# A change to a kernel

A Trainium2 kernel in raw Bass. Each change is traced through the code before it is run; then its result is given, and at the end why.

## The inputs

The reference program's inputs, by name, type and shape:

~~~text
x: float32 [3125, 64]
src: int32 [53125]
dst: int32 [53125]
edge_attr_64: float32 [53125, 64]
L0_gnn_W: float32 [64, 64]
L1_gnn_W_msg: float32 [2, 192, 128]
L1_gnn_b_msg: float32 [2, 128]
L1_gnn_W_ih: float32 [2, 128, 192]
L1_gnn_W_hh: float32 [2, 64, 192]
L1_gnn_b_ih: float32 [2, 192]
L1_gnn_b_hh: float32 [2, 192]
~~~

## The kernel

This version passes the check below. Parts that the changes do not touch are left out, as marked.

~~~python
from contextlib import ExitStack
import concourse.bass as bass
from concourse import mybir
N, H, E = 3125, 64, 53125
P = 125
NB = N // P
EC = E // P
GD, WIN = 5, 128
NG = N // GD
SD, SC = 25, 4
NS = N // SD
SWIN = SC * 128
XMAX2 = float(2 ** 30)
LO = 2048.0
# ... lines 15 to 33 stand in the diff
def build(nc, x, src, dst, e, w0, w_msg, b_msg, w_ih, w_hh, b_ih, b_hh, out):
    f32, f16, bf16, i32 = mybir.dt.float32, mybir.dt.float16, mybir.dt.bfloat16, mybir.dt.int32
    ALU, ACT = mybir.AluOpType, mybir.ActivationFunctionType
    ctx = ExitStack()
    with ctx:
        def sb(name, shape, dt=f32):
            return ctx.enter_context(nc.sbuf_tensor(name, shape, dt))
        def sem(name):
            return ctx.enter_context(nc.semaphore(name))
        big = sb("big", [128, (NB * N + 1) // 2])
# ... lines 44 to 50 stand in the diff
        loscale = sb("loscale", [128, 1])
        eps_col = sb("eps_col", [128, 1])
        w0t = sb("w0t", [128, H])
# ... lines 54 to 57 left out
        A3 = big[:, :].bitcast(f16)[:, 0:NB * N].rearrange("p (s d) -> p s d", s=NB)
        def carve(base):
            at = [0]
            def take(n, dt=f32):
                words = n if dt in (f32, i32) else (n + 1) // 2
                piece = base[:, at[0]:at[0] + words]
                at[0] += words
                assert at[0] <= base.shape[1], at[0]
# ... lines 66 to 80 stand in the diff
        H1 = take(NB * H).rearrange("p (b f) -> p b f", b=NB)
        agg = [take(TILE) for _ in range(2)]
        rz = take(4 * 2 * H).rearrange("p (b f) -> p b f", b=4)
        cand = take(4 * H).rearrange("p (b f) -> p b f", b=4)
        rest = take(4 * H).rearrange("p (b f) -> p b f", b=4)
# ... lines 86 to 93 stand in the diff
        dst_f, src_f = take(EC + 1), take(EC)
        q5, hi_f, tmp_f, key = take(EC), take(EC), take(EC), take(EC)
# ... lines 96 to 120 left out
        bias_f = [take(4 * H) for _ in range(2)]
        btmp = take(4 * H)
# ... lines 123 to 128 stand in the diff
        zero_st = take(2 * H)
# ... lines 130 to 132 left out
        wg_l = [take(H + 1) for _ in range(2)]
        maskm1 = take(N)
# ... lines 135 to 141 stand in the diff
        out3 = out.rearrange("(b p) f -> p b f", p=P)
        h_dram3 = h_dram.rearrange("(b p) f -> p b f", p=P)
        dst_in, src_in, x_in, w_in = sem("dst_in"), sem("src_in"), sem("x_in"), sem("w_in")
        consts = sem("consts")
        first_diag, first_row = sem("first_diag"), sem("first_row")
        rows_ready, found = sem("rows_ready"), sem("found")
        key_ready, key_out = sem("key_ready"), sem("key_out")
        ptrs_ready, kwin_in, ewin_in = sem("ptrs_ready"), sem("kwin_in"), sem("ewin_in")
        ewin_ready, win_t, est_t = sem("ewin_ready"), sem("win_t"), sem("est_t")
        stats_ready, stats_sum, flag_ready = sem("stats_ready"), sem("stats_sum"), sem("flag_ready")
        wt_ready, wt_copied, wp_ready, w_done = sem("wt_ready"), sem("wt_copied"), sem("wp_ready"), sem("w_done")
        dve_c, act_c, pool_c = sem("dve_c"), sem("act_c"), sem("pool_c")
        one_ready = sem("one_ready")
# ... lines 155 to 161 stand in the diff
        sweep_ready, agg_ready = sem("sweep_ready"), sem("agg_ready")
        gates_ready, gates_free = sem("gates_ready"), sem("gates_free")
        var_ready, std_ready = sem("var_ready"), sem("std_ready")
# ... lines 165 to 171 stand in the diff
        y_ready, out_done = sem("y_ready"), sem("out_done")
        gen_c, stage_in, gone_ready, gused = sem("gen_c"), sem("stage_in"), sem("gone_ready"), sem("gused")
        pass_zeroed, pass_done, sums_ready = sem("pass_zeroed"), sem("pass_done"), sem("sums_ready")
        gz_ready, hstore, idx_set, neg_ready = sem("gz_ready"), sem("hstore"), sem("idx_set"), sem("neg_ready")
        block = ctx.enter_context(nc.Block())
        @block.sync
        def _(sp):
            sp.dma_start(dst_i[0:P, 0:EC], dst.rearrange("(p c) -> p c", c=EC)).then_inc(dst_in, 16)
# ... lines 180 to 182 left out
            sp.dma_start(src_i[0:P, :], src.rearrange("(p c) -> p c", c=EC)).then_inc(src_in, 16)
            sp.dma_start(X0[0:P, :, :], x.rearrange("(b p) f -> p b f", p=P)).then_inc(x_in, 16)
            sp.wait_ge(key_ready, 1)
            sp.dma_start(key_dram.rearrange("(p c) -> p c", c=EC), key[0:P, :]).then_inc(key_out, 16)
            def load_windows(it, slots, wait):
# ... lines 188 to 207 stand in the diff
                with sp.Fori(0, EC) as c:
                    sp.wait_ge(gused, c + (EC + 1))
                    sp.dma_start(stage[0:P, H:2 * H], e3[:, bass.ds(c, 1), :].rearrange("p c f -> p (c f)")
                                 ).then_inc(estage_in, 16)
                for r, hbuf in ((1, X0), (2, H1)):
                    sp.wait_ge(h_ready, NT * r)
                    sp.dma_start(h_dram3, hbuf[0:P, :, :]).then_inc(hstore, 16)
# ... lines 215 to 225 left out
        def _(pool):
# ... lines 227 to 264 left out
            for j in range(5):
                pool.indirect_dma_start(out=kwin[0:P, j, :], out_offset=None, in_=key_rows,
                                        in_offset=bass.IndirectOffsetOnAxis(ap=ptr_i[0:P, j:j + 1], axis=0)
                                        ).then_inc(kwin_in, 16)
# ... lines 269 to 275 stand in the diff
                pool.memset(stage, 1.0).then_inc(pass_zeroed, 1)
# ... lines 277 to 294 left out
            with pool.If(bad_inputs == 0):
                for t in range(NT):
                    cols = slice(TILE * t, TILE * t + len(blocks_of(t)) * P)
# ... lines 298 to 303 left out
        def _(dve):
            ch = Chain(dve, dve_c)
            v = nc.vector
# ... lines 307 to 313 stand in the diff
            dve.wait_ge(first_row, 1)
# ... lines 315 to 317 left out
            ch.wait()
# ... lines 319 to 348 left out
            v.tensor_copy(estart_i[0:1, :], bank(3, NS, 1)).then_inc(estart_ready, 1)
            dve.wait_ge(ewin_in, 16)
            v.tensor_copy(ewin_f[0:P, :], ewin_i[0:P, :]).then_inc(ewin_ready, 1)
# ... lines 352 to 358 stand in the diff
            ch.done(v.tensor_tensor(hi_c, hi_i, gbase, ALU.subtract))
            v.tensor_copy(hi2, hi_c.unsqueeze(2).to_broadcast([128, NG, 2]))
# ... lines 361 to 374 left out
            for r in range(2):
# ... lines 376 to 393 left out
                ch.done(v.scalar_tensor_tensor(bsel[0:3, :], bpart[2][0:3, :], ident[0:3, 2:3], bsel[0:3, :], ALU.mult, ALU.add))
# ... lines 395 to 436 stand in the diff
                    ch.add(v.bn_stats(bst[0:P, i, :], y[0:P, b, :]))
                ch.wait()
                for i, b in enumerate(blocks_of(t)):
                    ch.add(v.bn_aggr(mv[0:P, b, :], bst[0:P, i, :]))
                ch.wait()
            def normalize(y, blks):
                for b in blks:
# ... lines 444 to 525 stand in the diff
                    dve.wait_ge(gused, c + (q * EC + 1))
                    v.tensor_scalar(one_n[0:P, :], iota_n[0:P, :], dst_f[0:P, bass.ds(c, 1)], None, ALU.is_equal
                                    ).then_inc(gone_ready, 1)
                dve.wait_ge(pass_done, q + 1)
                for t in range(NT):
                    w = len(blocks_of(t)) * P
                    ch.add(v.tensor_copy(sums[:, TILE * t:TILE * t + w], bank(t, w)))
                ch.wait()
                dve.sem_inc(sums_ready, 1)
            def neg_h(r):
                dve.wait_ge(he_ready, NT * (r + 1))
                ch.done(v.tensor_tensor(hneg[0:H, :], maskm1[0:H, :], HE[0:H, :], ALU.mult))
                v.tensor_copy(hneg[H:H + 1, :], maskm1[H:H + 1, :]).then_inc(neg_ready, 1)
# ... lines 539 to 564 left out
        def _(act):
# ... lines 566 to 577 left out
            for r in range(2):
# ... lines 579 to 647 stand in the diff
            with act.If(bad_inputs == 0):
# ... lines 649 to 652 left out
        def _(pe):
            mm = nc.tensor.matmul
# ... lines 655 to 657 left out
            for r in range(2):
                for k, c in enumerate((0, 2, 1, 1)):
                    ins = nc.tensor.transpose(bank(6 + r, 4 * H)[:, k * H:(k + 1) * H], wm_in[r][0:H, c, :],
# ... lines 661 to 669 left out
            for c in range(SC):
                ins = nc.tensor.transpose(bank(2)[:, c * NS:(c + 1) * NS],
# ... lines 672 to 674 left out
            mm(bank(3, 5, 1), ones[:, 0:1], stats, start=True, stop=True).then_inc(stats_sum, 1)
            pe.wait_ge(wt_copied, 2)
            for r in range(2):
                if r:
                    pe.wait_ge(w_done, 1)
                mm(bank(4)[:, 0:3 * H], wmt[r][:, 0:2 * H], wi_in[r], start=True, stop=True)
# ... lines 681 to 756 stand in the diff
                    if gen:
                        mm(PS[0:P, at, lo:lo + 4 * H], hneg[0:H + 1, b * P:(b + 1) * P], w_gen[r][0:H + 1, :],
# ... lines 759 to 765 stand in the diff
                for i, b in enumerate(blocks_of(t)):
# ... lines 767 to 806 stand in the diff
                    pe.wait_ge(sums_ready, q)
                if q > 2:
                    pe.wait_ge(he_ready, NT * (q - 2))
                    pe.wait_ge(gates_free, NT * (q - 2))
                    pe.wait_ge(neg_ready, 2 + q - 2)
                if q == 0:
                    pe.wait_ge(pass_zeroed, 2)
                tiles = [(t, len(blocks_of(t)) * P) for t in range(NT)]
                for t, w in tiles:
                    mm(bank(t, w), zero_st[0:P, :], iota_n[0:P, TILE * t:TILE * t + w], start=True, stop=False)
                with pe.Fori(0, EC) as c:
                    pe.wait_ge(gone_ready, c + (q * EC + 1))
                    if q == 1:
                        pe.wait_ge(estage_in, c * 16 + 16)
                    if q >= 2:
                        pe.wait_ge(stage_in, c * 16 + ((q - 2) * EC + 1) * 16)
                    for t, w in tiles:
                        ins = mm(bank(t, w), stage[0:P, :], one_n[0:P, TILE * t:TILE * t + w], start=False, stop=False)
                    ins.then_inc(gused, 1)
                for t, w in tiles:
                    ins = mm(bank(t, w), zero_st[0:P, :], iota_n[0:P, TILE * t:TILE * t + w], start=False, stop=True)
                ins.then_inc(pass_done, 1)
# ... lines 829 to 861 left out
~~~

## The check

Each version is built for the chip and then run in the instruction-level simulator with its race detector on. The run must end, and the outputs must be finite and agree with the reference within bounds. A version can fail by a data race, a semaphore race, a deadlock, NaN or inf, wrong values, a read of memory that it has not written, or a refusal by the build. The simulator fills memory that was never written with NaN and refuses most reads of bytes that still belong to an earlier tile.

## Change 1, to the kernel above

~~~diff
--- before.py
+++ after.py
@@ -15,19 +15,25 @@
 EPS = 1e-5
 TILE = 4 * P
 NT = 7
-UNITS = 3 + (NG + 3) // 4
-ITS = 15
+STEP = 2 * P
+ITS = N // STEP
+SG, SS, SU = STEP // GD, STEP // SD, 13
+LG, LS, LU = SG // 2, SS // 2, 7
+BATCHES = tuple((8 * i, 8 if i < 5 else 10) for i in range(6))
+UCREDIT = 6
+GC = 9
+UBANK = (0, 1, 2, 3, 6)
 KW = 126
 def blocks_of(t):
     return range(4 * t, min(4 * t + 4, NB))
 class Chain:
-    def __init__(self, eng, sem):
-        self.eng, self.sem, self.n = eng, sem, 0
+    def __init__(self, eng, sem, base=0):
+        self.eng, self.sem, self.n, self.base = eng, sem, 0, base
     def add(self, ins):
         self.n += 1
         ins.then_inc(self.sem, 1)
     def wait(self):
-        self.eng.wait_ge(self.sem, self.n)
+        self.eng.wait_ge(self.sem, self.base + self.n)
     def done(self, ins):
         self.add(ins)
         self.wait()
@@ -44,7 +50,7 @@
         HE = sb("HE", [128, N])
         rdeg = sb("rdeg", [128, N])
         X0 = sb("X0", [128, NB, H])
-        work = sb("work", [128, 7400])
+        work = sb("work", [128, 7760])
         ident = sb("ident", [128, 128])
         ones = sb("ones", [128, 128])
         onesb = sb("onesb", [128, 128], bf16)
@@ -66,15 +72,21 @@
                 return piece if dt == f32 else piece.bitcast(dt)[:, 0:n]
             return take
         take = carve(work)
+        xparts = take(NB * 2 * H, f16).rearrange("p (b f) -> p b f", b=NB)
         iota_k = take(128, bf16)
         iota_d = take(SD)
         lo2 = take(2 * NG, bf16).rearrange("p (g t) -> p g t", t=2)
         hi2 = take(2 * NG, bf16).rearrange("p (g t) -> p g t", t=2)
         ecode = take(SC * NS).rearrange("p (s c) -> p s c", c=SC)
-        one_lo = [take(10 * 128, bf16).rearrange("p (g k) -> p g k", g=10) for _ in range(2)]
-        one_hi = [take(10 * KW, bf16).rearrange("p (g k) -> p g k", g=10) for _ in range(2)]
-        one_e = take(8 * SC * SD).rearrange("p (s c d) -> p s c d", s=8, c=SC)
-        ering = take(8 * SC * H).rearrange("p (s c f) -> p s c f", s=8, c=SC)
+        more = carve(rdeg)
+        one_lo = [more(m * 128, bf16).rearrange("p (g k) -> p g k", g=m) for m in (8, 8, 10)]
+        one_hi = [t(m * KW, bf16).rearrange("p (g k) -> p g k", g=m) for t, m in ((more, 8), (more, 8), (take, 10))]
+        one_e_flat = take(SS * SC * SD)
+        one_e = one_e_flat.rearrange("p (c s d) -> p s c d", s=SS, c=SC)
+        ering = take(SS * SC * H).rearrange("p (s c f) -> p s c f", s=SS, c=SC)
+        gsum = more(STEP)
+        gmv, grstd, grn = more(4).rearrange("p (b s) -> p b s", b=2), more(2), more(2)
+        gbst = more(12).rearrange("p (b s) -> p b s", b=2)
         estart_i = take(NS, i32)
         take = carve(work)
         parts = [take(NB * 2 * H, f16).rearrange("p (b f) -> p b f", b=NB) for _ in range(2)]
@@ -86,8 +98,6 @@
         bst = take(6 * 4).rearrange("p (b s) -> p b s", b=4)
         mv = take(2 * NB).rearrange("p (b s) -> p b s", b=NB)
         rstd = take(NB)
-        rnode = take(NB)
-        rdiag = rz.rearrange("p b f -> p (b f)")[:, 0:TILE].rearrange("p (b c) -> p b c", c=P)
         take = carve(big)
         dst_i = take(EC + 1, i32)
         src_i = take(EC, i32)
@@ -123,6 +133,7 @@
         bpart = [take(4 * H, bf16) for _ in range(3)]
         bsel = take(4 * H)
         iota_n = take(N)
+        xrest = iota_n[:, 0:NB * H].rearrange("p (b f) -> p b f", b=NB)
         one_n = take(N)
         sums = take(N)
         stage = take(2 * H)
@@ -135,7 +146,7 @@
         PS = ctx.enter_context(nc.psum_tensor("PS", [128, 8, 512], f32))
         def bank(b, cols=512, rows=128, n=1):
             return PS[0:rows, b, 0:cols] if n == 1 else PS[0:rows, b:b + n, 0:cols]
-        one_eb = one_e.bitcast(bf16).rearrange("p s c (d t) -> p s c d t", t=2)
+        one_eb = one_e_flat.bitcast(bf16).rearrange("p (c n t) -> p c n t", c=SC, t=2)
         W_LOADS = 16 * (2 + 2 * (4 + 2 * 3))
         key_dram = nc.dram_tensor("key_scratch", [E], f32).ap()
         h_dram = nc.dram_tensor("h_scratch", [N, H], f32).ap()
@@ -155,7 +166,7 @@
         onee_ready = sem("onee_ready")
         unit_ready, unit_free = sem("unit_ready"), sem("unit_free")
         esum_ready, esum_free = sem("esum_ready"), sem("esum_free")
-        e_in = [sem(f"e_in{i}") for i in range(8)]
+        e_in = [sem(f"e_in{i}") for i in range(SS)]
         e_used = sem("e_used")
         estart_ready = sem("estart_ready")
         parts_ready = sem("parts_ready")
@@ -165,7 +176,11 @@
         rz_ready, cand_ready, tanh_ready = sem("rz_ready"), sem("cand_ready"), sem("tanh_ready")
         h_ready, rest_ready, rest_used = sem("h_ready"), sem("rest_ready"), sem("rest_used")
         ht_ready, he_ready = sem("ht_ready"), sem("he_ready")
-        esum_copied, deg_ready, rdiag_ready = sem("esum_copied"), sem("deg_ready"), sem("rdiag_ready")
+        xhigh_ready, xrest_ready = sem("xhigh_ready"), sem("xrest_ready")
+        esum_copied = sem("esum_copied")
+        gsum_ready, gsum_copied, gcn_ready, gcn_used = sem("gsum_ready"), sem("gsum_copied"), sem("gcn_ready"), sem("gcn_used")
+        gvar_ready, gstd_ready, gcn_c = sem("gvar_ready"), sem("gstd_ready"), sem("gcn_c")
+        gcn_ok = sem("gcn_ok")
         spread_ready, rdeg_ready, emean_ready = sem("spread_ready"), sem("rdeg_ready"), sem("emean_ready")
         idx_ok, estage_in = sem("idx_ok"), sem("estage_in")
         cand_used, w0t_ready = sem("cand_used"), sem("w0t_ready")
@@ -188,20 +203,20 @@
                 for k in range(0, slots, 4):
                     here = range(k, min(k + 4, slots))
                     _, starts = nc.values_load_multi_w_load_instructions(
-                        estart_i[0:1, bass.ds(it * 8 + k, len(here))], engines=[mybir.EngineType.SP],
+                        estart_i[0:1, bass.ds(it * SS + k, len(here))], engines=[mybir.EngineType.SP],
                         min_val=0, max_val=E - SWIN)
                     for s, at in zip(here, starts):
                         if wait:
-                            sp.wait_ge(e_used, it * 8 + (s - 7))
+                            sp.wait_ge(e_used, it * SS + (s + 1 - SS))
                         sp.dma_start(ering[:, s, :, :],
                                      e[bass.ds(at, SWIN), :].rearrange("(p c) f -> p c f", c=SC)
                                      ).then_inc(e_in[s], 16)
             def usual():
                 sp.wait_ge(estart_ready, 1)
-                load_windows(0, 8, False)
+                load_windows(0, SS, False)
                 with sp.Fori(1, ITS) as it:
-                    load_windows(it, 8, True)
-                load_windows(ITS, 5, True)
+                    load_windows(it, SS, True)
+                load_windows(ITS, LS, True)
             def general():
                 sp.wait_ge(gz_ready, 2)
                 e3 = e.rearrange("(p c) f -> p c f", c=EC)
@@ -269,7 +284,13 @@
             pool.indirect_dma_start(out=ewin_i[0:P, :], out_offset=None, in_=dst.rearrange("(n o) -> n o", o=1),
                                     in_offset=bass.IndirectOffsetOnAxis(ap=ptr_i[0:P, 5:6], axis=0)
                                     ).then_inc(ewin_in, 16)
+            pool.wait_ge(x_in, 16)
+            pool.tensor_copy(xparts[0:P, :, 0:H], X0[0:P, :, :]).then_inc(xhigh_ready, 1)
+            pool.wait_ge(xhigh_ready, 1)
+            nc.gpsimd.tensor_tensor(xrest[0:P, :, :], X0[0:P, :, :], xparts[0:P, :, 0:H], ALU.subtract
+                                    ).then_inc(xrest_ready, 1)
             def general():
+                pool.wait_ge(parts_ready, 1)
                 pool.iota(iota_n, pattern=[[1, N]], base=0, channel_multiplier=0,
                           allow_small_or_imprecise_dtypes=True).then_inc(gz_ready, 1)
                 pool.memset(zero_st, 0.0).then_inc(pass_zeroed, 1)
@@ -307,7 +328,7 @@
             MAGIC = 12582912.0
             dve.wait_ge(dst_in, 32)
             ch.done(v.tensor_copy(dst_f[0:P, :], dst_i[0:P, :]))
-            dve.wait_ge(consts, 19)
+            dve.wait_ge(consts, 20)
             v.tensor_scalar(diag[0:P, 0:P], ident[0:P, 0:P], dst_f[0:P, 0:1], None, ALU.mult).then_inc(first_diag, 1)
             ch.done(v.tensor_scalar(q5[0:P, :], dst_f[0:P, 0:EC], 0.2, -0.4, ALU.mult, ALU.add))
             ch.done(v.tensor_scalar(q5[0:P, :], q5[0:P, :], MAGIC, -MAGIC, ALU.add, ALU.add))
@@ -352,7 +373,7 @@
             dve.wait_ge(win_t, 1)
             ch.done(v.tensor_copy(key_i[:, 0:500], bank(0, 500)))
             ch.done(v.tensor_copy(key_i[:, 500:NG], bank(1, NG - 500)))
-            dve.wait_ge(consts, 21)
+            dve.wait_ge(consts, 22)
             ch.done(v.tensor_scalar(lo_i, key_i, 127, None, ALU.bitwise_and))
             ch.done(v.tensor_scalar(hi_i, key_i, 7, None, ALU.logical_shift_right))
             v.tensor_copy(lo2, lo_i.unsqueeze(2).to_broadcast([128, NG, 2]))
@@ -395,42 +416,79 @@
                 v.tensor_copy(bias3[r][0:3, :], bsel[0:3, :]).then_inc(w_done, 1)
             dve.wait_ge(w0t_ready, 1)
             v.tensor_scalar(w0t[:, :], bank(6, H), loscale[:, 0:1], None, ALU.mult).then_inc(w_done, 1)
-            def build_step(it, ng, ns):
+            def one_hots(it, i, ng):
+                first, size = BATCHES[i]
+                m = min(size, ng - first)
+                if m <= 0:
+                    return
+                dve.wait_ge(unit_ready, it * SU + (UCREDIT + (2 * (i - 2) if i > 2 else (-5, -3, 0)[i])))
+                for two, codes in ((one_lo[i % 3], lo2), (one_hi[i % 3], hi2)):
+                    v.tensor_tensor(
+                        two[:, 0:m, 0:KW].rearrange("p g (k t) -> p g k t", t=2),
+                        codes[:, bass.ds(it * SG + first, m), :].unsqueeze(2).to_broadcast([128, m, KW // 2, 2]),
+                        iota_k[:, 0:KW].rearrange("p (k t) -> p k t", t=2).unsqueeze(1).to_broadcast([128, m, KW // 2, 2]),
+                        ALU.is_equal).then_inc(one_ready, 1)
+            def one_es(it, ns):
                 dve.wait_ge(esum_ready, it + 1)
-                for k in range(0, ns, 4):
-                    m = min(4, ns - k)
-                    v.tensor_tensor(one_e[:, k:k + m, :, :],
-                                    ecode[:, bass.ds(it * 8 + k, m), :].unsqueeze(3).to_broadcast([128, m, SC, SD]),
-                                    iota_d.unsqueeze(1).unsqueeze(1).to_broadcast([128, m, SC, SD]),
+                for k in range(0, ns, 5):
+                    v.tensor_tensor(one_e[:, k:k + 5, :, :],
+                                    ecode[:, bass.ds(it * SS + k, 5), :].unsqueeze(3).to_broadcast([128, 5, SC, SD]),
+                                    iota_d.unsqueeze(1).unsqueeze(1).to_broadcast([128, 5, SC, SD]),
                                     ALU.is_equal).then_inc(onee_ready, 1)
-                for h in range((ng + 9) // 10):
-                    m = min(10, ng - 10 * h)
-                    dve.wait_ge(unit_ready, it * 10 + (1, 3, 6, 8)[h])
-                    for two, codes in ((one_lo[h % 2], lo2), (one_hi[h % 2], hi2)):
-                        v.tensor_tensor(
-                            two[:, 0:m, 0:KW].rearrange("p g (k t) -> p g k t", t=2),
-                            codes[:, bass.ds(it * 40 + 10 * h, m), :].unsqueeze(2).to_broadcast([128, m, KW // 2, 2]),
-                            iota_k[:, 0:KW].rearrange("p (k t) -> p k t", t=2).unsqueeze(1).to_broadcast([128, m, KW // 2, 2]),
-                            ALU.is_equal).then_inc(one_ready, 1)
-            def spread(t):
-                blks = blocks_of(t)
-                if t:
-                    dve.wait_ge(spread_ready, t)
-                v.tensor_tensor(rdiag[0:P, 0:len(blks), :], ident[0:P, 0:P].unsqueeze(1).to_broadcast([P, len(blks), P]),
-                                rnode[0:P, blks[0]:blks[-1] + 1].unsqueeze(2).to_broadcast([P, len(blks), P]),
-                                ALU.mult).then_inc(rdiag_ready, 1)
-            def mean(T, t, gen):
-                if T < NT and not gen:
+            def x_plus_gcn(i, nb, gc):
+                dve.wait_ge(gcn_ready, i + 1)
+                gc.done(v.reciprocal(grn[0:P, 0:nb], bank(4)[0:P, nb * H:nb * H + nb]))
+                for b in range(nb):
+                    xb = X0[0:P, bass.ds(i * 2 + b, 1), :].rearrange("p b f -> p (b f)")
+                    ins = v.scalar_tensor_tensor(xb, bank(4)[0:P, b * H:(b + 1) * H], grn[0:P, b:b + 1], xb,
+                                                 ALU.mult, ALU.add)
+                    if b < nb - 1:
+                        gc.add(ins)
+                ins.then_inc(gcn_used, 1)
+                gc.wait()
+                dve.wait_ge(gcn_used, i + 1)
+                dve.sem_inc(gcn_ok, 1)
+                for b in range(nb):
+                    gc.add(v.bn_stats(gbst[0:P, b, :], X0[0:P, bass.ds(i * 2 + b, 1), :].rearrange("p b f -> p (b f)")))
+                gc.wait()
+                dve.sem_inc(gcn_ok, 1)
+                for b in range(nb):
+                    gc.add(v.bn_aggr(gmv[0:P, b, :], gbst[0:P, b, :]))
+                gc.wait()
+                v.tensor_copy(grstd[0:P, 0:nb], gmv[0:P, 0:nb, 1]).then_inc(gvar_ready, 1)
+            def gcn_normalize(i, nb, gc):
+                dve.wait_ge(gstd_ready, i + 1)
+                gc.done(v.reciprocal(grstd[0:P, 0:nb], grstd[0:P, 0:nb]))
+                for b in range(nb):
+                    xb = X0[0:P, bass.ds(i * 2 + b, 1), :].rearrange("p b f -> p (b f)")
+                    gc.add(v.tensor_scalar(xb, xb, gmv[0:P, b, 0:1], grstd[0:P, b:b + 1], ALU.subtract, ALU.mult))
+                gc.wait()
+            def build_step(it, ng, ns, prev):
+                gc = Chain(dve, gcn_c, (it - 1) * GC) if prev else None
+                for i in range(6):
+                    one_hots(it, i, ng)
+                    if i == 1:
+                        one_es(it, ns)
+                    if i == 3 and prev:
+                        x_plus_gcn(it - 1, 2, gc)
+                    if i == 4 and prev:
+                        gcn_normalize(it - 1, 2, gc)
+            def one_over_degree(t):
+                w = len(blocks_of(t)) * P
+                dve.wait_ge(spread_ready, t + 1)
+                v.reciprocal(rdeg[:, TILE * t:TILE * t + w], bank(7, w)).then_inc(rdeg_ready, 1)
+            def mean(S, t, gen):
+                if S < NT and not gen:
                     dve.wait_ge(rdeg_ready, t + 1)
                 w = len(blocks_of(t)) * P
-                if T >= 2:
-                    dve.wait_ge(gates_ready, T - 1)
+                if S >= 2:
+                    dve.wait_ge(gates_ready, S - 1)
                 if gen:
                     from_ = sums[:, TILE * t:TILE * t + w]
                 else:
-                    dve.wait_ge(sweep_ready, T + 1)
-                    from_ = bank(T % 2, w)
-                v.tensor_tensor(agg[T % 2][:, 0:w], from_, rdeg[:, TILE * t:TILE * t + w], ALU.mult
+                    dve.wait_ge(sweep_ready, S + 1)
+                    from_ = bank(S % 2, w)
+                v.tensor_tensor(agg[S % 2][:, 0:w], from_, rdeg[:, TILE * t:TILE * t + w], ALU.mult
                                 ).then_inc(agg_ready, 1)
             def moments(y, t):
                 for i, b in enumerate(blocks_of(t)):
@@ -444,82 +502,83 @@
                     ch.add(v.tensor_scalar(y[0:P, b, :], y[0:P, b, :], mv[0:P, b, 0:1], rstd[0:P, b:b + 1],
                                            ALU.subtract, ALU.mult))
                 ch.wait()
-            def hand_over(T, h, t, gen):
+            def hand_over(k, h, t, gen):
+                T = NT * k + t
                 blks = blocks_of(t)
                 sl = slice(blks[0], blks[-1] + 1)
                 if gen:
                     dve.sem_inc(h_ready, 1)
                     return
-                p = parts[(T // NT + 1) % 2]
+                p = parts[k]
                 v.tensor_copy(p[0:P, sl, 0:H], h[0:P, sl, :]).then_inc(h_ready, 1)
                 dve.wait_ge(h_ready, T + 1)
                 if T >= 1:
                     dve.wait_ge(rest_used, T)
                 v.tensor_tensor(rest[0:P, 0:len(blks), :], h[0:P, sl, :], p[0:P, sl, 0:H], ALU.subtract
                                 ).then_inc(rest_ready, 1)
-            def gcn(t, gen):
-                T, blks = t, blocks_of(t)
+            def gcn(t):
+                blks = blocks_of(t)
                 n, sl = len(blks), slice(blks[0], blks[-1] + 1)
-                dve.wait_ge(gates_ready, T + 1)
+                dve.wait_ge(gates_ready, t + 1)
                 v.tensor_tensor(X0[0:P, sl, :], X0[0:P, sl, :],
-                                bank(2 + 2 * (T % 2), n * H, P).rearrange("p (b f) -> p b f", f=H), ALU.add
+                                bank(2 + 2 * (t % 2), n * H, P).rearrange("p (b f) -> p b f", f=H), ALU.add
                                 ).then_inc(gates_free, 1)
-                dve.wait_ge(gates_free, T + 1)
+                dve.wait_ge(gates_free, t + 1)
                 moments(X0, t)
                 v.tensor_copy(rstd[0:P, sl], mv[0:P, sl, 1]).then_inc(var_ready, 1)
-                dve.wait_ge(std_ready, T + 1)
+                dve.wait_ge(std_ready, t + 1)
                 ch.done(v.reciprocal(rstd[0:P, sl], rstd[0:P, sl]))
                 normalize(X0, blks)
-                hand_over(T, X0, t, gen)
+                hand_over(0, X0, t, True)
             def gru(r, t, gen):
-                T, blks = NT * (r + 1) + t, blocks_of(t)
+                S, G, blks = NT * (r + gen) + t, NT * r + t, blocks_of(t)
                 n, sl = len(blks), slice(blks[0], blks[-1] + 1)
                 old = X0 if r == 0 else H1
-                gates = bank(2 + 2 * (T % 2), 512, P, 2).rearrange("p a (b f) -> p (a b) f", b=2)
-                dve.wait_ge(rz_ready, T - NT + 1)
+                gates = bank(2 + 2 * (S % 2), 512, P, 2).rearrange("p a (b f) -> p (a b) f", b=2)
+                dve.wait_ge(rz_ready, G + 1)
                 ch.done(v.tensor_tensor(cand[0:P, 0:n, :], rz[0:P, 0:n, 0:H], gates[:, 0:n, 3 * H:4 * H], ALU.mult))
                 v.tensor_tensor(cand[0:P, 0:n, :], cand[0:P, 0:n, :], gates[:, 0:n, 2 * H:3 * H], ALU.add
                                 ).then_inc(gates_free, 1)
-                dve.wait_ge(tanh_ready, T - NT + 1)
+                dve.wait_ge(tanh_ready, G + 1)
                 ch.done(v.tensor_tensor(H1[0:P, sl, :], old[0:P, sl, :], cand[0:P, 0:n, :], ALU.subtract))
                 ch.done(v.tensor_tensor(H1[0:P, sl, :], H1[0:P, sl, :], rz[0:P, 0:n, H:2 * H], ALU.mult))
                 v.tensor_tensor(H1[0:P, sl, :], H1[0:P, sl, :], cand[0:P, 0:n, :], ALU.add).then_inc(cand_used, 1)
-                dve.wait_ge(cand_used, T - NT + 1)
+                dve.wait_ge(cand_used, G + 1)
                 if r == 0:
-                    hand_over(T, H1, t, gen)
+                    hand_over(1, H1, t, gen)
                 else:
                     ch.done(v.tensor_tensor(H1[0:P, sl, :], H1[0:P, sl, :], X0[0:P, sl, :], ALU.add))
                     moments(H1, t)
             def rounds(gen):
-                for rnd in range(3):
-                    if gen and rnd:
-                        neg_h(rnd - 1)
-                        general_pass(2 + rnd)
+                if gen:
                     for t in range(NT):
-                        if rnd == t == 0 and not gen:
-                            spread(0)
-                        mean(NT * rnd + t, t, gen)
-                        if rnd == 0 and t + 1 < NT and not gen:
-                            spread(t + 1)
-                        if rnd == 0:
-                            gcn(t, gen)
-                        else:
-                            gru(rnd - 1, t, gen)
+                        mean(t, t, gen)
+                        gcn(t)
+                for r in range(2):
+                    if gen:
+                        neg_h(r)
+                        general_pass(3 + r)
+                    for t in range(NT):
+                        mean(NT * (r + gen) + t, t, gen)
+                        gru(r, t, gen)
                 v.tensor_copy(rstd[0:P, :], mv[0:P, :, 1]).then_inc(var_ready, 1)
-                dve.wait_ge(std_ready, NT + 1)
+                dve.wait_ge(std_ready, NT + 1 if gen else 1)
                 ch.done(v.reciprocal(rstd[0:P, :], rstd[0:P, :]))
                 normalize(H1, range(NB))
                 dve.sem_inc(y_ready, 1)
             def usual():
-                with dve.Fori(0, ITS) as it:
-                    build_step(it, 40, 8)
-                build_step(ITS, 25, 5)
-                dve.wait_ge(unit_ready, UNITS)
-                dve.wait_ge(deg_ready, 1)
-                ch.done(v.reciprocal(rnode[0:P, :], bank(7, NB, P)))
-                ch.done(v.tensor_copy(parts[0][0:P, :, 0:H], X0[0:P, :, :]))
-                ch.done(v.tensor_tensor(H1[0:P, :, :], X0[0:P, :, :], parts[0][0:P, :, 0:H], ALU.subtract))
-                v.tensor_scalar(parts[0][0:P, :, H:2 * H], H1[0:P, :, :], LO, None, ALU.mult).then_inc(parts_ready, 1)
+                build_step(0, SG, SS, False)
+                with dve.Fori(1, ITS) as it:
+                    build_step(it, SG, SS, True)
+                build_step(ITS, LG, LS, True)
+                gc = Chain(dve, gcn_c, ITS * GC)
+                x_plus_gcn(ITS, 1, gc)
+                gcn_normalize(ITS, 1, gc)
+                dve.wait_ge(unit_ready, UCREDIT + SU * ITS + LU)
+                dve.wait_ge(esum_ready, ITS + 2)
+                for t in range(NT):
+                    hand_over(0, X0, t, False)
+                    one_over_degree(t)
                 rounds(False)
             def general_pass(q):
                 with dve.Fori(0, EC) as c:
@@ -579,69 +638,77 @@
                 act.activation(bm3[r], bm_in[r].to_broadcast([128, 3]), ACT.Copy).then_inc(act_c, 1)
                 act.wait_ge(wt_ready, r + 1)
                 act.activation(wmt[r], bank(6 + r, 4 * H), ACT.Copy).then_inc(wt_copied, 1)
+            act.wait_ge(xrest_ready, 1)
+            act.activation(xparts[0:P, :, H:2 * H], xrest[0:P, :, :], ACT.Copy, scale=LO).then_inc(parts_ready, 1)
             def unit(it, u, n):
-                act.wait_ge(unit_ready, it * 10 + (u + 4))
+                act.wait_ge(unit_ready, it * SU + (u + 1 + UCREDIT))
                 act.activation(
-                    A3[:, :, bass.ds(it * 200 + 20 * u, n * GD)].rearrange("p s (g d) -> p s g d", g=n),
-                    bank(u % 5, n * P).rearrange("p (g s d) -> p s g d", g=n, d=GD), ACT.Copy
+                    A3[:, :, bass.ds(it * STEP + 20 * u, n * GD)].rearrange("p s (g d) -> p s g d", g=n),
+                    bank(UBANK[u % 5], n * P).rearrange("p (g s d) -> p s g d", g=n, d=GD), ACT.Copy
                 ).then_inc(unit_free, 1)
             def edge_sums(it, ns):
-                cols = bass.ds(it * 200, ns * SD)
+                cols = bass.ds(it * STEP, ns * SD)
                 act.wait_ge(esum_ready, it + 2)
                 act.activation(HE[H:128, cols], PS[H:128, 5, 0:ns * SD], ACT.Copy).then_inc(esum_copied, 1)
-                act.activation(rdeg[0:1, cols], PS[0:1, 6, 0:ns * SD], ACT.Copy).then_inc(esum_free, 1)
+                act.activation(HE[0:1, cols], PS[0:1, 5, STEP:STEP + ns * SD], ACT.Copy).then_inc(esum_free, 1)
+            def gcn_sums(i, nb):
+                act.wait_ge(gsum_ready, i + 1)
+                act.activation(gsum[:, 0:nb * P], bank(7, nb * P), ACT.Copy).then_inc(gsum_copied, 1)
+            def gcn_std(i, nb):
+                act.wait_ge(gvar_ready, i + 1)
+                act.activation(grstd[0:P, 0:nb], grstd[0:P, 0:nb], ACT.Sqrt, bias=eps_col[0:P, 0:1]).then_inc(gstd_ready, 1)
+            def build_step(it, units, ng, ns, prev):
+                for u in range(units):
+                    if u == 6 and prev:
+                        gcn_sums(it - 1, 2)
+                    if u == 8 and prev:
+                        gcn_std(it - 1, 2)
+                    if u == 11:
+                        edge_sums(it, ns)
+                    unit(it, u, min(4, ng - 4 * u))
+                if units < 11:
+                    gcn_std(it - 1, 2)
+                    edge_sums(it, ns)
+            def hand_over(k, t, gen):
+                T, blks = NT * k + t, blocks_of(t)
+                n, w, sl = len(blks), len(blks) * P, slice(blks[0], blks[-1] + 1)
+                if not gen:
+                    act.wait_ge(rest_ready, T + 1)
+                    a.activation(parts[k][0:P, sl, H:2 * H], rest[0:P, 0:n, :], ACT.Copy,
+                                 scale=LO).then_inc(rest_used, 1)
+                act.wait_ge(ht_ready, T + 1)
+                a.activation(HE[0:H, TILE * t:TILE * t + w], bank(6, w, H), ACT.Copy).then_inc(he_ready, 1)
             def rounds(gen):
-                def spread(t):
-                    w = len(blocks_of(t)) * P
-                    act.wait_ge(spread_ready, t + 1)
-                    a.activation(rdeg[:, TILE * t:TILE * t + w], bank(7, w), ACT.Copy).then_inc(rdeg_ready, 1)
-                def hand_over(T, t):
-                    blks = blocks_of(t)
-                    n, w, sl = len(blks), len(blks) * P, slice(blks[0], blks[-1] + 1)
-                    if not gen:
-                        act.wait_ge(rest_ready, T + 1)
-                        a.activation(parts[(T // NT + 1) % 2][0:P, sl, H:2 * H], rest[0:P, 0:n, :], ACT.Copy,
-                                     scale=LO).then_inc(rest_used, 1)
-                    act.wait_ge(ht_ready, T + 1)
-                    a.activation(HE[0:H, TILE * t:TILE * t + w], bank(6, w, H), ACT.Copy).then_inc(he_ready, 1)
-                if not gen:
-                    spread(0)
                 for t in range(NT):
                     blks = blocks_of(t)
                     sl = slice(blks[0], blks[-1] + 1)
-                    if not gen and t + 1 < NT:
-                        spread(t + 1)
-                    act.wait_ge(var_ready, t + 1)
-                    a.activation(rstd[0:P, sl], rstd[0:P, sl], ACT.Sqrt, bias=eps_col[0:P, 0:1]).then_inc(std_ready, 1)
-                    hand_over(t, t)
+                    if gen:
+                        act.wait_ge(var_ready, t + 1)
+                        a.activation(rstd[0:P, sl], rstd[0:P, sl], ACT.Sqrt, bias=eps_col[0:P, 0:1]).then_inc(std_ready, 1)
+                    hand_over(0, t, gen)
                 for r in range(2):
                     for t in range(NT):
-                        T, n = NT * (r + 1) + t, len(blocks_of(t))
-                        gates = bank(2 + 2 * (T % 2), 512, P, 2).rearrange("p a (b f) -> p (a b) f", b=2)
-                        act.wait_ge(gates_ready, T + 1)
-                        if T > NT:
-                            act.wait_ge(cand_used, T - NT)
+                        S, G, n = NT * (r + gen) + t, NT * r + t, len(blocks_of(t))
+                        gates = bank(2 + 2 * (S % 2), 512, P, 2).rearrange("p a (b f) -> p (a b) f", b=2)
+                        act.wait_ge(gates_ready, S + 1)
+                        if G > 0:
+                            act.wait_ge(cand_used, G)
                         a.activation(rz[0:P, 0:n, :], gates[:, 0:n, 0:2 * H], ACT.Sigmoid).then_inc(rz_ready, 1)
-                        act.wait_ge(gates_free, T + 1)
+                        act.wait_ge(gates_free, S + 1)
                         a.activation(cand[0:P, 0:n, :], cand[0:P, 0:n, :], ACT.Tanh).then_inc(tanh_ready, 1)
                         if r == 0:
-                            hand_over(T, t)
-                act.wait_ge(var_ready, NT + 1)
+                            hand_over(1, t, gen)
+                act.wait_ge(var_ready, NT + 1 if gen else 1)
                 a.activation(rstd[0:P, :], rstd[0:P, :], ACT.Sqrt, bias=eps_col[0:P, 0:1]).then_inc(std_ready, 1)
             def usual():
                 act.sem_inc(unit_free, 5)
                 act.sem_inc(esum_free, 1)
-                with act.Fori(0, ITS) as it:
-                    for u in range(5):
-                        unit(it, u, 4)
-                    edge_sums(it, 8)
-                    for u in range(5, 10):
-                        unit(it, u, 4)
-                for u in range(5):
-                    unit(ITS, u, 4)
-                edge_sums(ITS, 5)
-                for u in range(5, 7):
-                    unit(ITS, u, 4 if u < 6 else 1)
+                build_step(0, SU, SG, SS, False)
+                with act.Fori(1, ITS) as it:
+                    build_step(it, SU, SG, SS, True)
+                build_step(ITS, LU, LG, LS, True)
+                gcn_sums(ITS, 1)
+                gcn_std(ITS, 1)
                 rounds(False)
             act.wait_ge(flag_ready, 1)
             bad_inputs = act.value_load(flag[0:1, 0:1], min_val=0, max_val=5)
@@ -681,76 +748,100 @@
                 mm(bank(7)[:, 0:3 * H], wmt[r][:, 2 * H:4 * H], wi_in[r], start=True, stop=True)
                 mm(bank(5, 3 * H, 3), bm3[r], wi_in[r], start=True, stop=True).then_inc(wp_ready, 1)
             nc.tensor.transpose(bank(6, H), w0_in[0:H, :], ident[0:H, 0:H]).then_inc(w0t_ready, 1)
-            def build_step(it, ng, ns):
-                def adjacency(h):
-                    m = min(10, ng - 10 * h)
-                    pe.wait_ge(one_ready, it * 8 + (2 * h + 2))
-                    for i in range(m):
-                        g = 10 * h + i
-                        u, k = g // 4, g % 4
-                        if k == 0:
-                            pe.wait_ge(unit_free, it * 10 + (u + 1))
-                        ins = mm(bank(u % 5)[:, k * P:k * P + P], one_lo[h % 2][:, i, :], one_hi[h % 2][:, i, 0:P],
-                                 start=True, stop=True)
-                        if k == 3 or g == ng - 1:
-                            ins.then_inc(unit_ready, 1)
-                def edge_features(k):
-                    m = min(4, ns - k)
-                    pe.wait_ge(onee_ready, it * 2 + (k // 4 + 1))
-                    for s in range(k, k + m):
-                        pe.wait_ge(e_in[s], it * 16 + 16)
-                        for c in range(SC):
-                            ins = mm(PS[H:128, 5, s * SD:(s + 1) * SD], ering[:, s, c, :], one_e[:, s, c, :],
-                                     start=(c == 0), stop=(c == SC - 1))
-                        ins.then_inc(e_used, 1)
-                halves = (ng + 9) // 10
+            def adjacency(it, i, ng):
+                first, size = BATCHES[i]
+                m = min(size, ng - first)
+                if m <= 0:
+                    return
+                pe.wait_ge(one_ready, it * 12 + (2 * i + 2))
+                for g in range(first, first + m):
+                    u, k = g // 4, g % 4
+                    if k == 0:
+                        pe.wait_ge(unit_free, it * SU + (5 + (u - 4 if u > 4 else u - 2 if u < 3 else u - 7)))
+                    ins = mm(bank(UBANK[u % 5])[:, k * P:k * P + P], one_lo[i % 3][:, g - first, :],
+                             one_hi[i % 3][:, g - first, 0:P], start=True, stop=True)
+                    if k == 3 or g == ng - 1:
+                        ins.then_inc(unit_ready, 1)
+            def edge_features(it, k):
+                pe.wait_ge(onee_ready, it * 2 + (k // 5 + 1))
+                for s in range(k, k + 5):
+                    pe.wait_ge(e_in[s], it * 16 + 16)
+                    for c in range(SC):
+                        ins = mm(PS[H:128, 5, s * SD:(s + 1) * SD], ering[:, s, c, :], one_e[:, s, c, :],
+                                 start=(c == 0), stop=(c == SC - 1))
+                    ins.then_inc(e_used, 1)
+            def gcn_sweep(i, w, first, last):
+                for s in range(first, last):
+                    ins = mm(bank(7, w), xparts[0:P, s, :], A3[0:P, s, bass.ds(i * STEP, w)],
+                             start=(s == 0), stop=(s == NB - 1))
+                if last == NB:
+                    ins.then_inc(gsum_ready, 1)
+            def gcn_dense(i, nb):
+                pe.wait_ge(gsum_copied, i + 1)
+                for b in range(nb):
+                    ins = mm(bank(4)[0:P, b * H:(b + 1) * H], gsum[:, b * P:(b + 1) * P], w0t[:, :], start=True, stop=True)
+                ins.then_inc(gcn_ready, 1)
+            def degrees(it, nb, w, prev):
+                for c in range(SC):
+                    mm(PS[0:1, 5, STEP:STEP + w], onesb[:, 0:1], one_eb[:, c, 0:w, 1], start=(c == 0), stop=(c == SC - 1))
+                if prev:
+                    pe.wait_ge(gcn_used, it)
+                for b in range(nb):
+                    for c in range(SC):
+                        ins = mm(bank(4)[0:P, nb * H + b:nb * H + b + 1], one_eb[:, c, b * P:(b + 1) * P, 1],
+                                 onesb[:, 0:1], start=(c == 0), stop=(c == SC - 1))
+                ins.then_inc(esum_ready, 1)
+            def build_step(it, ng, ns, prev):
+                adjacency(it, 0, ng)
+                adjacency(it, 1, ng)
+                if prev:
+                    pe.wait_ge(unit_free, it * SU + 5)
+                    gcn_sweep(it - 1, STEP, 0, 12)
+                adjacency(it, 2, ng)
+                if prev:
+                    gcn_sweep(it - 1, STEP, 12, NB)
                 pe.wait_ge(esum_free, it + 1)
-                adjacency(0)
-                edge_features(0)
-                adjacency(1)
-                edge_features(4)
-                for c in range(SC):
-                    ins = mm(bank(6, ns * SD).rearrange("p (s d) -> p s d", d=SD), onesb[:, :],
-                             one_eb[:, 0:ns, c, :, 1], start=(c == 0), stop=(c == SC - 1))
-                ins.then_inc(esum_ready, 1)
-                for h in range(2, halves):
-                    adjacency(h)
-            def sweep(T, t, first, last):
+                edge_features(it, 0)
+                adjacency(it, 3, ng)
+                if prev:
+                    gcn_dense(it - 1, 2)
+                adjacency(it, 4, ng)
+                if ns > 5:
+                    edge_features(it, 5)
+                degrees(it, ns // 5, ns * SD, prev)
+                adjacency(it, 5, ng)
+            def sweep(S, t, first, last):
                 w = len(blocks_of(t)) * P
-                if first == 0 and T >= 2:
-                    pe.wait_ge(agg_ready, T - 1)
-                p = parts[(T // NT) % 2]
+                if first == 0 and S >= 2:
+                    pe.wait_ge(agg_ready, S - 1)
                 for s in range(first, last):
-                    if t == 0 and T and s % 4 == 0:
-                        pe.wait_ge(h_ready, T - NT + s // 4 + 1)
-                        pe.wait_ge(rest_used, T - NT + s // 4 + 1)
-                    ins = mm(bank(T % 2, w), p[0:P, s, :], A3[0:P, s, TILE * t:TILE * t + w],
+                    if t == 0 and s % 4 == 0:
+                        pe.wait_ge(h_ready, S + s // 4 + 1)
+                        pe.wait_ge(rest_used, S + s // 4 + 1)
+                    ins = mm(bank(S % 2, w), parts[S // NT][0:P, s, :], A3[0:P, s, TILE * t:TILE * t + w],
                              start=(s == 0), stop=(s == NB - 1))
                 if last == NB:
                     ins.then_inc(sweep_ready, 1)
             def spread(t):
                 w = len(blocks_of(t)) * P
-                pe.wait_ge(rdiag_ready, t + 1)
                 if t:
                     pe.wait_ge(rdeg_ready, t)
-                mm(bank(7, w), ones[0:P, :], rdiag[0:P, 0:w // P, :].rearrange("p b c -> p (b c)"),
-                   start=True, stop=True).then_inc(spread_ready, 1)
-            def dense(T, t, gen):
-                if T >= 2:
-                    pe.wait_ge(gates_free, T - 1)
-                pe.wait_ge(agg_ready, T + 1)
-                r = T // NT - 1
+                mm(bank(7, w), ones[0:1, :], HE[0:1, TILE * t:TILE * t + w], start=True, stop=True).then_inc(spread_ready, 1)
+            def dense(S, t, r, gen):
+                if S >= 2:
+                    pe.wait_ge(gates_free, S - 1)
+                pe.wait_ge(agg_ready, S + 1)
                 if r >= 0:
                     pe.wait_ge(he_ready, NT * r + t + 1)
                 if r == 0 and not gen:
                     pe.wait_ge(emean_ready, t + 1)
                 for i, b in enumerate(blocks_of(t)):
-                    mean = agg[T % 2][:, i * P:(i + 1) * P]
+                    mean = agg[S % 2][:, i * P:(i + 1) * P]
                     own = HE[:, b * P:(b + 1) * P]
                     if r < 0:
-                        ins = mm(PS[0:P, 2 + 2 * (T % 2), i * H:(i + 1) * H], mean, w0t[:, :], start=True, stop=True)
+                        ins = mm(PS[0:P, 2 + 2 * (S % 2), i * H:(i + 1) * H], mean, w0t[:, :], start=True, stop=True)
                         continue
-                    at = 2 + 2 * (T % 2) + i // 2
+                    at = 2 + 2 * (S % 2) + i // 2
                     lo = (i % 2) * 4 * H
                     mm(PS[0:P, at, lo:lo + 4 * H], own, w_he[r][:, :], start=True, stop=False)
                     mm(PS[0:P, at, lo:lo + 3 * H], mean, w_ag[r][:, :], start=False, stop=False)
@@ -759,7 +850,8 @@
                            start=False, stop=False)
                     ins = mm(PS[0:P, at, lo:lo + 4 * H], onesb[0:3, 0:P], bias3[r][0:3, :], start=False, stop=True)
                 ins.then_inc(gates_ready, 1)
-            def transposed(T, t, h):
+            def transposed(k, t):
+                T, h = NT * k + t, (X0, H1)[k]
                 pe.wait_ge(h_ready, T + 1)
                 if T >= 1:
                     pe.wait_ge(he_ready, T)
@@ -767,40 +859,39 @@
                     ins = nc.tensor.transpose(bank(6, 512, H)[:, i * P:(i + 1) * P], h[0:P, b, :], ident[0:P, 0:P])
                 ins.then_inc(ht_ready, 1)
             def rounds(gen):
-                hs = (X0, H1)
                 if gen:
                     for rnd in range(3):
                         general_pass(2 + rnd)
                         for t in range(NT):
-                            dense(NT * rnd + t, t, gen)
+                            dense(NT * rnd + t, t, rnd - 1, gen)
                             if rnd < 2:
-                                transposed(NT * rnd + t, t, hs[rnd])
+                                transposed(rnd, t)
                     return
+                for t in range(NT):
+                    spread(t)
+                    transposed(0, t)
+                for S in range(2 * NT):
+                    r, t = S // NT, S % NT
+                    sweep(S, t, 0, 10)
+                    if 2 <= S < NT + 2:
+                        transposed(1, S - 2)
+                    if S:
+                        dense(S - 1, (S - 1) % NT, (S - 1) // NT, gen)
+                    sweep(S, t, 10, NB)
+                dense(2 * NT - 1, NT - 1, 1, gen)
+            def usual():
+                pe.sem_inc(unit_ready, UCREDIT)
+                pe.sem_inc(esum_ready, 1)
+                build_step(0, SG, SS, False)
                 pe.wait_ge(parts_ready, 1)
-                for rnd in range(3):
-                    for t in range(NT):
-                        T = NT * rnd + t
-                        sweep(T, t, 0, 10)
-                        if T > 1 and T - 2 < 2 * NT:
-                            transposed(T - 2, (T - 2) % NT, hs[(T - 2) // NT])
-                        if rnd == 0:
-                            spread(t)
-                        if T:
-                            dense(T - 1, (T - 1) % NT, gen)
-                        sweep(T, t, 10, NB)
-                dense(3 * NT - 1, NT - 1, gen)
-            def usual():
-                pe.sem_inc(unit_ready, 3)
-                pe.sem_inc(esum_ready, 1)
-                with pe.Fori(0, ITS) as it:
-                    build_step(it, 40, 8)
-                build_step(ITS, 25, 5)
+                with pe.Fori(1, ITS) as it:
+                    build_step(it, SG, SS, True)
+                build_step(ITS, LG, LS, True)
+                pe.wait_ge(unit_free, 5 + SU * ITS + LU)
+                gcn_sweep(ITS, P, 0, NB)
+                gcn_dense(ITS, 1)
+                pe.wait_ge(esum_copied, ITS + 1)
                 pe.wait_ge(esum_free, ITS + 2)
-                for b in range(NB):
-                    ins = mm(bank(7)[0:P, b:b + 1], rdeg[0:1, b * P:(b + 1) * P], ones[0:1, 0:1], start=True, stop=True)
-                ins.then_inc(deg_ready, 1)
-                pe.wait_ge(unit_free, 5 + UNITS - 3)
-                pe.wait_ge(esum_copied, ITS + 1)
                 rounds(False)
             def general_pass(q):
                 if q:
~~~

### Trace

1. The hunks in order.
- Constants: STEP=250, ITS=12, SG=50, SS=10, SU=13, LG=25, LS=5, LU=7, BATCHES, UCREDIT=6, GC=9, UBANK. `Chain` gets a base.
- `work` grows to 7760 words; the first carve gets `xparts`; the one-hot buffers, all but the third `one_hi`, and g* scratch move into `rdeg`; `one_e` is laid out c-major.
- `rnode` and `rdiag` go; `xrest` aliases `iota_n`; `one_eb` is reshaped.
- Semaphores are added and two removed; there are ten `e_in`.
- SP ring of ten slots. Pool builds `xparts` high and `xrest`; general waits `parts_ready`. `consts` waits become 20 and 22.
- DVE, ACT and PE: in the usual path the GCN layer is folded into the build steps, rounds cover only two GRU rounds, and degrees go to HE row 0.

2. Space in the carves. `work`: 1600+64+25+625+625+500+630+1000+2560+125 = 7754, below 7760. `rdeg`: 512+512+640+504+504+250+4+2+2+12 = 2942, below 3125. The second carve ends near 6923. `work` adds 1440 bytes per partition; the whole total cannot be formed from the printed lines.

3. `consts` 19→20 and 21→22: who supplies the extra increment? `one_lo` has 128 columns, only KW=126 are written by `one_hots`, and the matmul reads `one_lo[i % 3][:, g - first, :]` in full. The two pad columns need initial contents from omitted lines. `one_lo` went from two buffers to three, and both thresholds rise by exactly one, consistent with an omitted loop over `one_lo`. The deciding line is left out; nothing printed contradicts it.

4. One-hot reuse. After unit u of step it, `unit_ready` = 6+13it+u+1. Batch 0 reuses buffer 0 from batch 3 of the step before (units 6,7): 13it+1, and the wait is 6-5=1. Batch 1 follows units 8,9: 13it+3, wait 3. Batch 2 follows units 10-12: 13it+6, wait 6. Batches 3, 4, 5 wait 8, 10, 12, after units 1, 3, 5. At it=0 the credit 6 meets 1, 3, 6. `one_ready` grows by 12 a step, matching `it * 12 + (2 * i + 2)`. At it=12 batch 3 has one group and 4, 5 return on both engines.

5. Unit banks. For u>4 the prior user u-5 gives 13it+u+1, matching 5+(u-4). For u=0,1,2 the prior users are units 10,11,12: 3,4,5, matching 5+u-2. For u=3,4 they are units 8,9: 1,2, matching 5+u-7. Bank 6 at u=4 of step 0 was read for `w0t`; batch 2 waits `one_ready`, issued by DVE later in its strict FIFO. Closed.

6. Edge ring. Slot s waits `e_used` ≥ (it-1)*10+s+1. `onee_ready` is two per step, and `one_es` waits `esum_ready` it+1, so `degrees` of the step before has finished with `one_e`. Index c*250+s*25+d in `one_e` equals n=s*25+d in `one_eb`; t=1 is the upper half of the fp32 one. Bank 5 holds features on partitions 64-127 and degrees on partition 0, columns 250-499. Does the degree group's start flag clear the feature bits? The Trainium skill's PSUM page clears bits by bank and 32-partition quadrant, and the quadrants differ. Bank 5 reuse waits `esum_free`.

7. Bank 4. `gcn_dense(it-1)` fills columns 0-127; `degrees(it)` fills 128,129 only after `gcn_used` ≥ it, so DVE has read the previous pair. At it=12 the degree column is 64, free by that wait, and `gcn_dense(12,1)` then writes 0-63. Each later start flag clears bits, not data, by the same page, so the degree columns survive. No PE write to bank 4 overlaps the DVE reads.

8. Bank 7 and `gsum`. `gcn_sweep` of the next step follows the `gsum_copied` wait of `gcn_dense`; ACT rewrites `gsum` after a `gsum_ready` that PE issues behind the older dense. A3 columns of it-1 are complete at `unit_free` ≥ 13it+5; ACT meanwhile writes other columns.

9. DVE chain. Per step: reciprocal 1, first add 1, bn_stats 2, bn_aggr 2, reciprocal 1, normalize 2 = 9 = GC. Bases are (it-1)*9 and 12*9. The second add of X0 signals `gcn_used`, waited before bn_stats, so the same-engine read that the Trainium skill's VectorE page says needs a semaphore has one. `gcn_ok` is never waited on; harmless. `scalar_tensor_tensor` has one PSUM tensor and one SBUF tensor, legal.

10. Could the engines cycle within a step? PE: batches 0,1,2 with the sweep, edge 0, batch 3, dense, batch 4, edge 5, degrees, batch 5. ACT does units 0-5, then `gcn_sums` (PE has finished the sweep), units 6,7, `gcn_std`. DVE does batch 3, then `x_plus_gcn`, then batch 4, normalize, 5. Dense precedes batch 4 on PE, so DVE is never needed earlier. `gcn_std` follows units 6,7, and `edge_sums` at u=11 follows `degrees`, before batch 5's later units. Step 12 has units 0-6, then `gcn_std(11)` and `edge_sums(12)`: no cycle.

11. X inputs. Pool waits `x_in`, writes the high half, waits `xhigh_ready`, writes `xrest`; ACT waits `xrest_ready` and signals `parts_ready`, which PE waits before the first sweep. In the usual path X0 is changed by DVE only after `gcn_ready`. `iota_n` in the general path waits `parts_ready`, closing the alias.

12. Transition. DVE waits `unit_ready` 169 = 6+156+7 and `esum_ready` 14 = 1+13. `parts[0]` overwrites `xparts` after `gcn_ready` 13, which follows the last sweep. `rest` lies in `ering`, whose readers precede `esum_ready`. `rdeg` is rewritten only after one-hots, `gsum` and g* scratch are done. PE waits `esum_copied` 13 and `esum_free` 14 before reading HE row 0; `spread(t)` precedes `transposed(0,t)`, so ACT overwrites that row after the read.

13. Rounds. `sweep(7)` waits `h_ready` 8..14: its first part needs 8-10; its last needs 14, and `dense(6)` precedes it. `transposed(1,5)` runs at S=7 and `transposed(1,6)` at S=8; ACT signals `rest_used` 14 before blocking on `ht_ready` 14. `dense(t)` precedes `transposed(1,t)`, so HE is read before replacement. `var_ready` and `std_ready` are 1 in this path, and the general path keeps NT+1. The Pool mean of edge sums is omitted; `rdeg_ready` still has seven increments for it.

14. Weighing. The riskiest new access is the in-loop sweep over A3 while ACT fills later columns, closed by `pe.wait_ge(unit_free, it * SU + 5)`. The residual doubt is the omitted pad loop and total space. Every printed count agrees, so the forecast is a pass.

Verdict before the run: it passes the check (chance of passing: 77 in 100).

### Result

The version failed with a data race.

~~~text
RaceCondition: Single-core race (core 0)
WRITE(big) without proper synchronization with prior op READ(big) which is Activation instruction #27, but this WRITE is only synchronized with Activation instructions through #26.
Prior Instruction I-2214 : ACT Activation wait:S[xrest_ready]>=1 out=[dt.float16@work_set+64:[[15520, 125], [128, 25], [1, 64]]] in=[dt.float32@big_set+21526:[[39063, 125], [1, 1600]], 0, 2048, 0] func=ActivationFunctionType.Copy  update:S[parts_ready]++1
Current Instruction I-2230 : ACT Activation wait:S[unit_ready]>=7 out=[dt.float16@big_set:[[78126, 128], [3125, 25], [1, 20]]] in=[dt.float32@PS_set:[[4096, 128], [5, 25], [125, 4], [1, 5]], 0, 1, 0] func=ActivationFunctionType.Copy  update:S[unit_free]++1
~~~

## Trying a fix

The prior read is ACT instruction #27, I-2214, the scaled copy out of `xrest`; the write is I-2230, the first `unit` copy into `A3`. Both lie in `big`. `xrest` aliases `iota_n` and covers words 21526 to 23125. Slot 14 of `A3` starts at 14*3125 = 43750 halfwords, word 21875, so columns 0 to 19 of that slot fall inside it. Between the two, ACT waits only for `unit_ready`, and nothing behind that count has waited for `parts_ready`: PE waits for it after `build_step(0, ...)`. The change's new `xrest` line over `big`, with no wait for this reader, set it off. Step 11 closed only the alias with `iota_n`. A repair must make ACT wait for its own copy before any `A3` write; placed directly after the copy, the wait serves both paths.

~~~diff
--- before.py
+++ after.py
@@ -641,4 +641,5 @@
             act.wait_ge(xrest_ready, 1)
             act.activation(xparts[0:P, :, H:2 * H], xrest[0:P, :, :], ACT.Copy, scale=LO).then_inc(parts_ready, 1)
+            act.wait_ge(parts_ready, 1)
             def unit(it, u, n):
                 act.wait_ge(unit_ready, it * SU + (u + 1 + UCREDIT))
~~~

Every `A3` write follows the new wait in ACT's program order, so each is ordered behind the read of `xrest`. The copy depends only on `xrest_ready`, so the wait cannot deadlock. `parts_ready` is incremented once in the printed code, so its other waits keep their counts, and no space is added. The remaining doubt is a second fault that this early stop hid, in the loops, the handover or the omitted setup lines; the printed counts and orders there agree. Chance of passing: 80 in 100.

The patched version passed the check.

The pass confirms that a wait on the reader's own increment orders the pair, and that no second fault was hidden behind it for this check; the patched version was not run on a chip. The patch cures the fault and keeps the whole change. It gives up only the overlap of the `xrest` copy's end with ACT's following instructions. The general path gets the wait too, though its printed lines write no `A3`. No other printed place needs mending. Two sentences written before the run need correction. Between the copy and the first `unit`, ACT waits not only for `unit_ready` but also for `flag_ready`; the setter of `flag_ready` is not printed, and the message shows that this wait does not order the pair. Nor must the wait stand on ACT: a wait for `parts_ready` on PE before the first matmul of unit 0 would also order the write, because ACT's `unit_ready` wait counts that unit.

## Why change 1 failed

Deciding rule, from the message and the rule that same-engine waits are often required: ACT's own order does not count as completion. The early `unit_free` credits come from `act.sem_inc(unit_free, 5)`, attached to no activation and with no wait for the copy before it, so they do not show the copy complete either.

Before the change, DVE put the remainder of X0 into `H1`, in `work`, so no `A3` write met it.

Harm on a chip is unclear and not run. The Trainium skill calls ScalarE's queue strict FIFO and says that back-to-back ACTIVATEs overlap by about 93 ns. In a partition, unit 0's columns of slot 14 touch `xrest` elements 349 to 358, early in a 1600-element read.

The trace in hindsight. Step 11 went wrong. It closed `xrest` with "`iota_n` in the general path waits `parts_ready`, closing the alias", testing one alias only. `A3 = big[:, :].bitcast(f16)[:, 0:NB * N]` covers all of `big` but its last fp16 slot, so ACT's unit writes were a second tenant. Step 11 took `xrest_ready` and PE's `parts_ready` wait as enough and did not ask who next overwrites the bytes ACT was reading.

The printed lines showed it: the reader and `unit` stand next to each other on ACT, and the failing version had no wait on `parts_ready` between them. The patched version adds that one line.

Step 14 named the in-loop sweep over `A3` as the riskiest new access; the fault was elsewhere. The sums of step 2 and the counts of steps 4, 5 and 9 hold on recount.

To carry over. When scratch is placed in a buffer that another view covers whole, list every later writer of those bytes, including the next instruction on the reader's own engine. Then find what orders each such write after the read's completion, such as a wait on the reader's own completion increment, either on the writer's engine or on another engine whose later increment the writer waits for.
